# Two graph layers over 32 batches in raw Bass: software-pipelined five-engine schedule with split fp32r matmuls and hand-placed semaphores

A Trainium2 kernel in raw Bass, reviewed for correctness before it was run.

## The reference

~~~python
import numpy as np
import jax
import jax.numpy as jnp
def _softmax(x, axis=-1):
    return jax.nn.softmax(x, axis=axis)
def _gelu(x):
    return jax.nn.gelu(x, approximate=True)
def _silu(x):
    return jax.nn.silu(x)
def _sigmoid(x):
    return jax.nn.sigmoid(x)
def _layernorm(x, axis=-1, eps=1e-05):
    m = jnp.mean(x, axis=axis, keepdims=True)
    v = jnp.var(x, axis=axis, keepdims=True)
    return (x - m) / jnp.sqrt(v + eps)
def _scatter_add(tgt, idx, src, axis=0):
    return tgt.at[idx].add(src)
def _segment_sum(src, seg, n):
    return jax.ops.segment_sum(src, seg, n)
kernel_name = 'mk_adj_preln_d2_adj_r2_d39924'
def setup_inputs(seed: int=0):
    np.random.seed(seed)
    _w = jnp.asarray
    def _rec_inputs():
        import jax
        import jax.numpy as jnp
        _gk = jax.random.key(seed)
        x = -0.0003929 + 0.9999 * jax.random.normal(jax.random.fold_in(_gk, 1), (32, 256, 512), jnp.float32)
        _a = jax.random.bernoulli(jax.random.fold_in(_gk, 2), 0.015625, (256, 256))
        _a = jnp.logical_or(_a, jnp.swapaxes(_a, -1, -2))
        _a = jnp.logical_or(_a, jnp.eye(256, dtype=bool))
        _af = _a.astype(jnp.float32)
        _af = _af * jax.random.uniform(jax.random.fold_in(_gk, 3), (256, 256), jnp.float32, 0.05, 0.198159)
        adj = _af
        return (x, adj)
    x, adj = _rec_inputs()
    def _L0_gnn_setup():
        import jax, jax.numpy as jnp
        import numpy as np
        NEG_SLOPE = 0.01
        key = jax.random.key(seed)
        k1, k2, k3, k4, k5 = jax.random.split(key, 5)
        B, C, N, O = (32, 256, 512, 256)
        x = jax.random.normal(k1, (B, C, N), dtype=jnp.float32)
        wq = jax.random.normal(k2, (C,), dtype=jnp.float32) * (1.0 / np.sqrt(C))
        wk = jax.random.normal(k3, (C,), dtype=jnp.float32) * (1.0 / np.sqrt(C))
        wm = jax.random.normal(k4, (O, C), dtype=jnp.float32) * (1.0 / np.sqrt(C))
        bm = jax.random.normal(k5, (O,), dtype=jnp.float32) * 0.01
        return {'x': x, 'wq': wq, 'wk': wk, 'wm': wm, 'bm': bm}
    _L0_gnn_all = _L0_gnn_setup()
    _L0_gnn_in = {k: v for k, v in _L0_gnn_all.items() if k in ('wq', 'wk', 'bm')}
    del _L0_gnn_all
    def _L1_gnn_setup():
        import jax, jax.numpy as jnp
        import numpy as np
        EPS = 1e-08
        def _row_stochastic_causal(A, causal_mask):
            A = A * causal_mask
            deg = jnp.maximum(A.sum(axis=-1, keepdims=True), EPS)
            return A / deg
        key = jax.random.key(seed)
        k = jax.random.split(key, 5)
        B, N, D = (4, 1024, 512)
        s = 1.0 / np.sqrt(D)
        h = jax.random.normal(k[0], (B, N, D), dtype=jnp.float32)
        W_lang = jax.random.normal(k[1], (D, D), dtype=jnp.float32) * s
        W_grav = jax.random.normal(k[2], (D, D), dtype=jnp.float32) * s
        W_V = jax.random.normal(k[3], (D, D), dtype=jnp.float32) * s
        W_O = jax.random.normal(k[4], (D, D), dtype=jnp.float32) * s
        causal_mask = jnp.tril(jnp.ones((N, N), dtype=jnp.float32))
        gate_logit = jnp.zeros((), jnp.float32)
        log_sigma = jnp.zeros((), jnp.float32)
        return {'h': h, 'causal_mask': causal_mask, 'W_lang': W_lang, 'W_grav': W_grav, 'W_V': W_V, 'W_O': W_O, 'gate_logit': gate_logit, 'log_sigma': log_sigma}
    _L1_gnn_all = _L1_gnn_setup()
    _L1_gnn_in = {k: v for k, v in _L1_gnn_all.items() if k in ('W_lang', 'W_grav', 'W_V', 'W_O', 'gate_logit', 'log_sigma')}
    del _L1_gnn_all
    return {'x': x, 'adj': adj, 'L0_gnn_wq': _L0_gnn_in['wq'], 'L0_gnn_wk': _L0_gnn_in['wk'], 'L0_gnn_bm': _L0_gnn_in['bm'], 'L1_gnn_W_lang': _L1_gnn_in['W_lang'], 'L1_gnn_W_grav': _L1_gnn_in['W_grav'], 'L1_gnn_W_V': _L1_gnn_in['W_V'], 'L1_gnn_W_O': _L1_gnn_in['W_O'], 'L1_gnn_gate_logit': _L1_gnn_in['gate_logit'], 'L1_gnn_log_sigma': _L1_gnn_in['log_sigma']}
def reference(x, adj, L0_gnn_wq, L0_gnn_wk, L0_gnn_bm, L1_gnn_W_lang, L1_gnn_W_grav, L1_gnn_W_V, L1_gnn_W_O, L1_gnn_gate_logit, L1_gnn_log_sigma):
    import jax
    import jax.numpy as jnp
    def _L0_gnn_ref(x, wq, wk, wm, bm):
        import jax, jax.numpy as jnp
        import numpy as np
        NEG_SLOPE = 0.01
        q = jnp.einsum('c,bcn->bn', wq, x)
        k = jnp.einsum('c,bcn->bn', wk, x)
        scores = q[:, None, :] + k[:, :, None]
        scores = jnp.where(scores > 0, scores, NEG_SLOPE * scores)
        att = jax.nn.softmax(scores, axis=-1)
        agg = jnp.einsum('bcn,bmn->bcm', x, att)
        out = jnp.einsum('oc,bcm->bom', wm, agg) + bm[None, :, None]
        return jax.nn.relu(out)
    def _L1_gnn_ref(h, causal_mask, W_lang, W_grav, W_V, W_O, gate_logit, log_sigma):
        import jax, jax.numpy as jnp
        import numpy as np
        EPS = 1e-08
        def _row_stochastic_causal(A, causal_mask):
            A = A * causal_mask
            deg = jnp.maximum(A.sum(axis=-1, keepdims=True), EPS)
            return A / deg
        z_l = jnp.einsum('bnd,ed->bne', h, W_lang)
        z_g = jnp.einsum('bnd,ed->bne', h, W_grav)
        v = jnp.einsum('bnd,ed->bne', h, W_V)
        N = h.shape[-2]
        not_eye = 1.0 - jnp.eye(N, dtype=h.dtype)
        zn = z_l / jnp.maximum(jnp.linalg.norm(z_l, axis=-1, keepdims=True), EPS)
        A_l = jnp.maximum(jnp.einsum('bnd,bmd->bnm', zn, zn), 0.0) * not_eye
        sq = jnp.sum(z_g * z_g, axis=-1, keepdims=True)
        d2 = jnp.maximum(sq + jnp.swapaxes(sq, -1, -2) - 2.0 * jnp.einsum('bnd,bmd->bnm', z_g, z_g), 0.0)
        sigma = jnp.exp(log_sigma)
        A_g = jnp.exp(-d2 / (2.0 * sigma * sigma)) * not_eye
        K_l = _row_stochastic_causal(A_l, causal_mask)
        K_g = _row_stochastic_causal(A_g, causal_mask)
        w_l = jax.nn.sigmoid(gate_logit)
        K = w_l * K_l + (1.0 - w_l) * K_g
        out = jnp.einsum('bnm,bmd->bnd', K, v)
        return jnp.einsum('bnd,ed->bne', out, W_O)
    h = jnp.maximum(_layernorm(x, axis=-1), 0.0)
    x = x + _L0_gnn_ref(h, L0_gnn_wq, L0_gnn_wk, adj, L0_gnn_bm)
    h = jnp.maximum(_layernorm(x, axis=-1), 0.0)
    x = x + _L1_gnn_ref(h, adj, L1_gnn_W_lang, L1_gnn_W_grav, L1_gnn_W_V, L1_gnn_W_O, L1_gnn_gate_logit, L1_gnn_log_sigma)
    return x
_drawn_inputs = setup_inputs
def setup_inputs(seed=0):
    import zlib
    import numpy as np
    out = dict(_drawn_inputs(seed))
    spreads = {}
    factors = {'L0_gnn_wq': 8.0, 'L0_gnn_wk': 8.0, 'L0_gnn_bm': 6.6, 'L1_gnn_W_lang': 5.415}
    for name, (base, spread) in spreads.items():
        noise = np.random.default_rng([zlib.crc32(name.encode()), seed]).standard_normal(out[name].shape)
        drawn = base * np.exp(spread * noise) if base else spread * noise
        out[name] = jnp.asarray(drawn.astype(out[name].dtype))
    for name, factor in factors.items():
        out[name] = (out[name] * factor).astype(out[name].dtype)
    return out
~~~

## The kernel

A first version; none has passed the check yet.

The kernel runs both pre-norm graph layers for all 32 batches on one core, overlapping layer 1 of batch b with layer 0 of batch b+1 and the first norm of batch b+2. Matrix products use a high and a low fp32r part in three passes. The leaky-ReLU softmax is factored into row and column exponentials, and W_V and W_O are folded into one matrix beforehand. Dependencies are carried by counting semaphores, with rolled loops over batch pairs and the last two batches peeled.

~~~python
from collections import namedtuple
from contextlib import ExitStack
import concourse.bass as bass
from concourse import mybir
Batch = namedtuple("Batch", "n p half")
def after(b, k):
    return Batch(b.n + k, (b.p + k) % 2, b.half + (b.p + k) // 2)
def graph_layers_kernel(nc, x, adj, adj_wq_wk, bm, wl_t, wg_t, wv, wo_t, gate_logit, log_sigma, out):
    f32 = mybir.dt.float32
    f32r = mybir.dt.float32r
    ALU = mybir.AluOpType
    ACT = mybir.ActivationFunctionType
    AX_X = mybir.AxisListType.X
    B, C, N = x.shape
    P = 128
    RT = C // P
    FT = N // P
    CQ = C + 2
    LN_EPS = 1e-5
    DEG_EPS = 1e-8
    NORM_EPS = 1e-8
    SLOPE = 0.01
    SHIFT = 44.0
    T_MAX = 2 * SHIFT / (1 - SLOPE)
    x_v = x.rearrange("b (r p) n -> b p r n", p=P)
    out_v = out.rearrange("b (r p) n -> b p r n", p=P)
    ctx = ExitStack()
    with ctx:
        def sb(name, shape, dt=f32):
            return ctx.enter_context(nc.sbuf_tensor(name, shape, dt))
        def sem(name):
            return ctx.enter_context(nc.semaphore(name))
        ident = sb("ident", [P, P])
        ones_col = sb("ones_col", [P, 1])
        minus_half = sb("minus_half", [P, RT])
        neg_shift = sb("neg_shift", [P, 1])
        adj_off = sb("adj_off", [P, RT, C])
        bm_col = sb("bm_col", [P, RT])
        wcat = sb("wcat", [P, RT, CQ])
        wcat_hi = sb("wcat_hi", [P, RT, CQ], f32r)
        wcat_lo = sb("wcat_lo", [P, RT, CQ], f32r)
        stage_a = sb("stage_a", [P, FT, N])
        stage_b = sb("stage_b", [P, FT, N])
        wl_hi = sb("wl_hi", [P, FT, N], f32r)
        wl_lo = sb("wl_lo", [P, FT, N], f32r)
        wg_hi = sb("wg_hi", [P, FT, N], f32r)
        wg_lo = sb("wg_lo", [P, FT, N], f32r)
        m_hi = sb("m_hi", [P, FT, N], f32r)
        m_lo = sb("m_lo", [P, FT, N], f32r)
        gate_in = sb("gate_in", [P, 2])
        gate_exp = sb("gate_exp", [P, 2])
        gate_den = sb("gate_den", [P, 2])
        gate_inv = sb("gate_inv", [P, 2])
        xt = [sb(f"xt{p}", [P, RT, N]) for p in range(2)]
        x1 = [sb(f"x1_{p}", [P, RT, N]) for p in range(2)]
        stats = sb("stats", [P, 2, RT, 6])
        mean_var = sb("mean_var", [P, 2, RT, 2])
        var_eps = sb("var_eps", [P, 2, RT])
        rstd = sb("rstd", [P, 2, RT])
        shift = sb("shift", [P, 2, RT])
        h = sb("h", [P, RT, N])
        h_hi = sb("h_hi", [P, RT, N], f32r)
        h_lo = sb("h_lo", [P, RT, N], f32r)
        gt_hi = sb("gt_hi", [P, FT, C], f32r)
        gt_lo = sb("gt_lo", [P, FT, C], f32r)
        qk = sb("qk", [P, FT, 2])
        q_top = sb("q_top", [P, 1])
        q_max = sb("q_max", [P, 1])
        cols = sb("cols", [P, 2, FT])
        a_col = sb("a_col", [P, FT])
        b_col = sb("b_col", [P, FT])
        r_col = sb("r_col", [P, FT])
        r_row = sb("r_row", [P, N])
        pw = sb("pw", [P, FT, N])
        pw_hi = sb("pw_hi", [P, FT, N], f32r)
        pw_lo = sb("pw_lo", [P, FT, N], f32r)
        pair_sum = sb("pair_sum", [P, 2, N])
        pw_sum = sb("pw_sum", [P, N])
        rinv_col = sb("rinv_col", [P, FT])
        rinv_row = sb("rinv_row", [P, N])
        yn = sb("yn", [P, RT, N])
        h2 = sb("h2", [P, RT, N])
        h2t_hi = sb("h2t_hi", [P, FT, C], f32r)
        h2t_lo = sb("h2t_lo", [P, FT, C], f32r)
        zl_hi = sb("zl_hi", [P, FT, C], f32r)
        zl_lo = sb("zl_lo", [P, FT, C], f32r)
        zg_hi = sb("zg_hi", [P, FT, C], f32r)
        zg_lo = sb("zg_lo", [P, FT, C], f32r)
        v_hi = sb("v_hi", [P, RT, N], f32r)
        v_lo = sb("v_lo", [P, RT, N], f32r)
        diag = sb("diag", [P, 4, P])
        sq = sb("sq", [P, 2, RT])
        sq_guard = sb("sq_guard", [P, RT])
        rnorm = sb("rnorm", [P, RT])
        norm_row = sb("norm_row", [P, 2, C])
        al = sb("al", [P, RT, C])
        dist = sb("dist", [P, RT, C])
        ag = sb("ag", [P, RT, C])
        kl = sb("kl", [P, RT, C])
        kg = sb("kg", [P, RT, C])
        kmat = sb("kmat", [P, RT, C])
        row_sum = sb("row_sum", [P, 2, RT])
        deg_scale = sb("deg_scale", [P, 2, RT])
        gate_coef = sb("gate_coef", [P, 2, RT])
        deg = sb("deg", [P, 2, RT])
        deg_guard = sb("deg_guard", [P, 2, RT])
        deg_inv = sb("deg_inv", [P, 2, RT])
        row_coef = sb("row_coef", [P, 2, RT])
        kt_hi = sb("kt_hi", [P, RT, C], f32r)
        kt_lo = sb("kt_lo", [P, RT, C], f32r)
        bank = [ctx.enter_context(nc.psum_tensor(f"bank{i}", [P, 512], f32)) for i in range(8)]
        GT_BANK = [4, 2, 3, 4]
        M_BANK = [0, 1, 5, 6]
        SUM_BANK, ROW_BANK, GL_BANK, GG_BANK, KT_BANK = 4, 7, 5, 6, 4
        names = """weights_in adj_in small_in wlg_in wvo_in x_in0 x_in1 stored0 stored1
            ident_zero ident_done consts_done adj_off_done wcat_split gate_exp_done gate_den_done
            gate_inv_done gate_coef_done wlg_hi wlg_lo m_done m_hi_done m_lo_done stage_free
            stats1 aggr1 var1 rstd1 shift1 h_done h_hi_done h_lo_done
            gt_done gt_hi_done qk_done gt_lo_done q_top_done q_row_done q_max_done cols_done
            exps_done r_row_done r_copied pw_done pw_hi_done pw_lo_done pair_done sum_done
            y_done sums_done rinv_done rinv_row_done rinv_copied yn_done relu_done x1_done
            stats2 aggr2 var2 rstd2 shift2 h2_done h2t_done h2t_hi_done h2t_lo_done
            zl_done zl_hi_done zl_lo_done zg_done zg_hi_done zg_lo_done
            gl_done gg_done sq_done guard_done rnorm_done norm_row_done norm_copied
            al_done dist_done dist2_done ag_done kl_done kg_done scale_done deg_done
            deg_guard_done deg_inv_done row_coef_done kg_scaled_done k_done
            kt_done kt_hi_done kt_lo_done v_done v_hi_done v_lo_done out_done added""".split()
        s = namedtuple("Semaphores", names)(*[sem(n) for n in names])
        x_in = [s.x_in0, s.x_in1]
        stored = [s.stored0, s.stored1]
        block = ctx.enter_context(nc.Block())
        def f(t):
            return t.bitcast(f32)
        @block.sync
        def _(sp):
            def load_x(b):
                sp.dma_start(xt[b.p][:, :, :], x_v[b.n]).then_inc(x_in[b.p], 16)
            def load_next_x(b):
                sp.wait_ge(s.x1_done, RT * (b.n + 1))
                load_x(after(b, 2))
            def store(b):
                sp.wait_ge(s.added, RT * (b.n + 1))
                sp.dma_start(out_v[b.n], x1[b.p][:, :, :]).then_inc(stored[b.p], 16)
            load_x(Batch(0, 0, 0))
            sp.dma_start(wcat[:, :, :], adj_wq_wk.rearrange("(r p) o -> p r o", p=P)).then_inc(s.weights_in, 16)
            sp.dma_start(bm_col[:, :], bm.rearrange("(r p) -> p r", p=P),
                         allow_slow_non_contiguous=True).then_inc(s.small_in, 16)
            load_x(Batch(1, 1, 0))
            sp.dma_start(gate_in[:, 0:1], gate_logit.partition_broadcast(P)).then_inc(s.small_in, 16)
            sp.dma_start(gate_in[:, 1:2], log_sigma.partition_broadcast(P)).then_inc(s.small_in, 16)
            sp.dma_start(stage_a[:, :, :], wl_t.rearrange("(t p) e -> p t e", p=P)).then_inc(s.wlg_in, 16)
            sp.dma_start(stage_b[:, :, :], wg_t.rearrange("(t p) e -> p t e", p=P)).then_inc(s.wlg_in, 16)
            sp.dma_start(adj_off[:, :, :], adj.rearrange("(r p) m -> p r m", p=P)).then_inc(s.adj_in, 16)
            sp.wait_ge(s.wlg_lo, 2)
            sp.dma_start(stage_a[:, :, :], wv.rearrange("(t p) d -> p t d", p=P)).then_inc(s.wvo_in, 16)
            sp.dma_start(stage_b[:, :, :], wo_t.rearrange("(t p) e -> p t e", p=P)).then_inc(s.wvo_in, 16)
            load_next_x(Batch(0, 0, 0))
            with sp.Fori(0, (B - 4) // 2) as i:
                for k in (1, 2):
                    b = Batch(2 * i + k, k % 2, i + k // 2)
                    load_next_x(b)
                    store(after(b, -1))
            for n in range(B - 3, B):
                if n + 2 < B:
                    load_next_x(Batch(n, n % 2, n // 2))
                store(Batch(n - 1, (n - 1) % 2, (n - 1) // 2))
            store(Batch(B - 1, (B - 1) % 2, (B - 1) // 2))
            for p in range(2):
                sp.wait_ge(stored[p], 16 * (B // 2))
        def run_batches(eng, iteration):
            with eng.Fori(0, (B - 2) // 2) as i:
                for p in range(2):
                    iteration(Batch(2 * i + p, p, i), True, True)
            iteration(Batch(B - 2, 0, B // 2 - 1), True, False)
            iteration(Batch(B - 1, 1, B // 2 - 1), False, False)
        FIRST = Batch(0, 0, 0)
        @block.tensor
        def _(pe):
            def product(dst, pairs):
                last = None
                for n, (lh, ll, rh, rl) in enumerate(pairs):
                    nc.tensor.matmul(dst, lh, rh, start=(n == 0), stop=False)
                    nc.tensor.matmul(dst, lh, rl, start=False, stop=False)
                    last = nc.tensor.matmul(dst, ll, rh, start=False, stop=(n == len(pairs) - 1))
                return last
            def row_of(dst, col):
                return nc.tensor.matmul(dst, col.broadcast_to((P, P)), ident[:, :], is_transpose=True,
                                        start=True, stop=True)
            def adj_h(c):
                pe.wait_ge(s.h_hi_done, c.n + 1)
                pe.wait_ge(s.h_lo_done, c.n + 1)
                for j in range(FT):
                    if j == FT - 1:
                        pe.wait_ge(s.gt_lo_done, FT * c.n + 1)
                    js = slice(j * P, (j + 1) * P)
                    product(bank[GT_BANK[j]][:, 0:CQ],
                            [(h_hi[:, r, js], h_lo[:, r, js], wcat_hi[:, r, :], wcat_lo[:, r, :])
                             for r in range(RT)]).then_inc(s.gt_done, 1)
            def max_q(c):
                pe.wait_ge(s.q_top_done, c.n + 1)
                row_of(bank[ROW_BANK][:, 0:P], q_top[:, 0:1]).then_inc(s.q_row_done, 1)
            def rows_r(c):
                pe.wait_ge(s.exps_done, 3 * (c.n + 1))
                for j in range(FT):
                    last = row_of(bank[ROW_BANK][:, j * P:(j + 1) * P], r_col[:, j:j + 1])
                last.then_inc(s.r_row_done, 1)
            def weighted(c, r):
                for j in range(FT):
                    if r == 0:
                        pe.wait_ge(s.pw_hi_done, FT * c.n + j + 1)
                        pe.wait_ge(s.pw_lo_done, FT * c.n + j + 1)
                        if j == 0:
                            pe.wait_ge(s.gt_lo_done, FT * (c.n + 1))
                    rs = slice(r * P, (r + 1) * P)
                    dst = bank[2 + r][:, :]
                    nc.tensor.matmul(dst, gt_hi[:, j, rs], pw_hi[:, j, :], start=(j == 0), stop=False)
                    nc.tensor.matmul(dst, gt_hi[:, j, rs], pw_lo[:, j, :], start=False, stop=False)
                    last = nc.tensor.matmul(dst, gt_lo[:, j, rs], pw_hi[:, j, :], start=False, stop=(j == FT - 1))
                last.then_inc(s.y_done, 1)
            def column_sums(c):
                pe.wait_ge(s.sum_done, c.n + 1)
                for j in range(FT):
                    last = nc.tensor.matmul(bank[SUM_BANK][:, j:j + 1], pw_sum[:, j * P:(j + 1) * P],
                                            ones_col[:, :], start=True, stop=True)
                last.then_inc(s.sums_done, 1)
            def rows_rinv(c, norms_before):
                pe.wait_ge(s.rinv_done, c.n + 1)
                pe.wait_ge(s.r_copied, c.n + 1)
                if norms_before:
                    pe.wait_ge(s.norm_copied, c.n)
                for j in range(FT):
                    last = row_of(bank[ROW_BANK][:, j * P:(j + 1) * P], rinv_col[:, j:j + 1])
                last.then_inc(s.rinv_row_done, 1)
            def transpose_h2(c):
                pe.wait_ge(s.h2_done, RT * (c.n + 1))
                for half in range(2):
                    for t in range(2):
                        for r in range(RT):
                            d = 2 * half + t
                            last = nc.tensor.transpose(bank[2 + half][:, t * C + r * P:t * C + (r + 1) * P],
                                                       h2[:, r, d * P:(d + 1) * P], ident[:, :])
                    last.then_inc(s.h2t_done, 1)
            def project(b, w_hi, w_lo, done, tiles):
                for e in tiles:
                    es = slice(e * P, (e + 1) * P)
                    last = product(bank[e // 2][:, (e % 2) * C:(e % 2 + 1) * C],
                                   [(w_hi[:, d, es], w_lo[:, d, es], h2t_hi[:, d, :], h2t_lo[:, d, :])
                                    for d in range(FT)])
                last.then_inc(done, 1)
            def gram(b, z_hi, z_lo, where, done):
                for r in range(RT):
                    rs = slice(r * P, (r + 1) * P)
                    last = product(bank[where][:, r * C:(r + 1) * C],
                                   [(z_hi[:, e, rs], z_lo[:, e, rs], z_hi[:, e, :], z_lo[:, e, :])
                                    for e in range(FT)])
                last.then_inc(done, 1)
            def rows_norms(b):
                pe.wait_ge(s.rnorm_done, b.n + 1)
                for r in range(RT):
                    row_of(bank[ROW_BANK][:, r * P:(r + 1) * P], rnorm[:, r:r + 1])
                for r in range(RT):
                    last = row_of(bank[ROW_BANK][:, C + r * P:C + (r + 1) * P], sq[:, 1, r:r + 1])
                last.then_inc(s.norm_row_done, 1)
            def values(b, r):
                rs = slice(r * P, (r + 1) * P)
                product(bank[r][:, :], [(h2t_hi[:, d, rs], h2t_lo[:, d, rs], m_hi[:, d, :], m_lo[:, d, :])
                                        for d in range(FT)]).then_inc(s.v_done, 1)
            def transpose_k(b):
                pe.wait_ge(s.k_done, RT * (b.n + 1))
                for m in range(RT):
                    for r in range(RT):
                        last = nc.tensor.transpose(bank[KT_BANK][:, m * C + r * P:m * C + (r + 1) * P],
                                                   kmat[:, r, m * P:(m + 1) * P], ident[:, :])
                last.then_inc(s.kt_done, 1)
            def mix(b):
                pe.wait_ge(s.kt_lo_done, b.n + 1)
                pe.wait_ge(s.v_lo_done, RT * (b.n + 1))
                for r in range(RT):
                    rs = slice(r * P, (r + 1) * P)
                    product(bank[GL_BANK + r][:, :],
                            [(kt_hi[:, m, rs], kt_lo[:, m, rs], v_hi[:, m, :], v_lo[:, m, :])
                             for m in range(RT)]).then_inc(s.out_done, 1)
            pe.wait_ge(s.ident_done, 1)
            pe.wait_ge(s.consts_done, 2)
            pe.wait_ge(s.wcat_split, 2)
            adj_h(FIRST)
            max_q(FIRST)
            rows_r(FIRST)
            pe.wait_ge(s.wvo_in, 32)
            for d in range(FT):
                for k in range(FT):
                    last = nc.tensor.matmul(bank[M_BANK[d]][:, :], stage_a[:, k, d * P:(d + 1) * P],
                                            stage_b[:, k, :], start=(k == 0), stop=(k == FT - 1))
                last.then_inc(s.m_done, 1)
            weighted(FIRST, 0)
            column_sums(FIRST)
            weighted(FIRST, 1)
            rows_rinv(FIRST, False)
            pe.wait_ge(s.m_lo_done, FT)
            transpose_h2(FIRST)
            def iteration(b, layer0, _):
                c = after(b, 1)
                pe.wait_ge(s.h2t_hi_done, 2 * (b.n + 1))
                pe.wait_ge(s.h2t_lo_done, 2 * (b.n + 1))
                project(b, wl_hi, wl_lo, s.zl_done, (0, 1))
                project(b, wl_hi, wl_lo, s.zl_done, (2, 3))
                if layer0:
                    adj_h(c)
                pe.wait_ge(s.zl_lo_done, 2 * b.n + 1)
                project(b, wg_hi, wg_lo, s.zg_done, (0, 1))
                if layer0:
                    max_q(c)
                pe.wait_ge(s.zl_lo_done, 2 * b.n + 2)
                project(b, wg_hi, wg_lo, s.zg_done, (2, 3))
                if layer0:
                    rows_r(c)
                pe.wait_ge(s.added, RT * b.n)
                gram(b, zl_hi, zl_lo, GL_BANK, s.gl_done)
                pe.wait_ge(s.zg_lo_done, 2 * (b.n + 1))
                gram(b, zg_hi, zg_lo, GG_BANK, s.gg_done)
                if layer0:
                    weighted(c, 0)
                    column_sums(c)
                rows_norms(b)
                if layer0:
                    weighted(c, 1)
                    rows_rinv(c, True)
                values(b, 0)
                transpose_k(b)
                values(b, 1)
                if layer0:
                    transpose_h2(c)
                mix(b)
            run_batches(pe, iteration)
        @block.scalar
        def _(act):
            def normalised(b, src, done, which, ready):
                act.wait_ge(ready, b.n + 1)
                for r in range(RT):
                    nc.scalar.activation(done[0][:, r, :], src[:, r, :], ACT.Relu,
                                         bias=shift[:, which, r:r + 1],
                                         scale=rstd[:, which, r:r + 1]).then_inc(done[1], 1)
            def high_h(a):
                act.wait_ge(s.h_done, RT * (a.n + 1))
                nc.scalar.copy(h_hi[:, :, :], h[:, :, :]).then_inc(s.h_hi_done, 1)
            def high_gt(c):
                for j in range(FT):
                    act.wait_ge(s.gt_done, FT * c.n + j + 1)
                    nc.scalar.copy(gt_hi[:, j, :], bank[GT_BANK[j]][:, 0:C]).then_inc(s.gt_hi_done, 1)
            def exps(c):
                act.wait_ge(s.cols_done, 2 * (c.n + 1))
                nc.scalar.activation(r_col[:, :], cols[:, 1, :], ACT.Exp, bias=neg_shift[:, 0:1],
                                     scale=1 - SLOPE).then_inc(s.exps_done, 1)
                nc.scalar.activation(a_col[:, :], cols[:, 0, :], ACT.Exp).then_inc(s.exps_done, 1)
                nc.scalar.activation(b_col[:, :], cols[:, 0, :], ACT.Exp, bias=neg_shift[:, 0:1],
                                     scale=SLOPE).then_inc(s.exps_done, 1)
            def copy_r(c):
                act.wait_ge(s.r_row_done, c.n + 1)
                nc.scalar.copy(r_row[:, :], bank[ROW_BANK][:, :]).then_inc(s.r_copied, 1)
            def high_pw(c):
                for j in range(FT):
                    act.wait_ge(s.pw_done, FT * c.n + j + 1)
                    nc.scalar.copy(pw_hi[:, j, :], pw[:, j, :]).then_inc(s.pw_hi_done, 1)
            def copy_rinv(c):
                act.wait_ge(s.rinv_row_done, c.n + 1)
                nc.scalar.copy(rinv_row[:, :], bank[ROW_BANK][:, :]).then_inc(s.rinv_copied, 1)
            def relu_y(c):
                for r in range(RT):
                    act.wait_ge(s.yn_done, RT * c.n + r + 1)
                    nc.scalar.activation(yn[:, r, :], yn[:, r, :], ACT.Relu,
                                         bias=bm_col[:, r:r + 1]).then_inc(s.relu_done, 1)
            def high(wait_on, count, dst, src, done):
                act.wait_ge(wait_on, count)
                nc.scalar.copy(dst, src).then_inc(done, 1)
            def two_tiles(t, i):
                return t[:, 2 * i:2 * i + 2, :].rearrange("p t c -> p (t c)")
            def high_h2t(c):
                for i in range(2):
                    high(s.h2t_done, 2 * c.n + i + 1, two_tiles(h2t_hi, i), bank[2 + i][:, :], s.h2t_hi_done)
            act.wait_ge(s.consts_done, 2)
            act.wait_ge(s.weights_in, 16)
            nc.scalar.copy(wcat_hi[:, :, :], wcat[:, :, :]).then_inc(s.wcat_split, 1)
            normalised(FIRST, xt[0], (h, s.h_done), 0, s.shift1)
            high_h(FIRST)
            act.wait_ge(s.small_in, 48)
            nc.scalar.activation(gate_exp[:, 0:1], gate_in[:, 0:1], ACT.Exp, scale=-1.0).then_inc(s.gate_exp_done, 1)
            nc.scalar.activation(gate_exp[:, 1:2], gate_in[:, 1:2], ACT.Exp).then_inc(s.gate_exp_done, 1)
            high_gt(FIRST)
            exps(FIRST)
            copy_r(FIRST)
            act.wait_ge(s.wlg_in, 32)
            nc.scalar.copy(wl_hi[:, :, :], stage_a[:, :, :]).then_inc(s.wlg_hi, 1)
            nc.scalar.copy(wg_hi[:, :, :], stage_b[:, :, :]).then_inc(s.wlg_hi, 1)
            high_pw(FIRST)
            act.wait_ge(s.h_lo_done, 1)
            act.wait_ge(s.gt_done, FT)
            normalised(after(FIRST, 1), xt[1], (h, s.h_done), 0, s.shift1)
            high_h(after(FIRST, 1))
            for d in range(FT):
                high(s.m_done, d + 1, m_hi[:, d, :], bank[M_BANK[d]][:, :], s.m_hi_done)
            copy_rinv(FIRST)
            relu_y(FIRST)
            normalised(FIRST, x1[0], (h2, s.h2_done), 1, s.shift2)
            high_h2t(FIRST)
            def iteration(b, layer0, norm0):
                c, a = after(b, 1), after(b, 2)
                high(s.zl_done, 2 * b.n + 1, two_tiles(zl_hi, 0), bank[0][:, :], s.zl_hi_done)
                high(s.zl_done, 2 * b.n + 2, two_tiles(zl_hi, 1), bank[1][:, :], s.zl_hi_done)
                if layer0:
                    high_gt(c)
                if norm0:
                    normalised(a, xt[a.p], (h, s.h_done), 0, s.shift1)
                    high_h(a)
                high(s.zg_done, 2 * b.n + 1, two_tiles(zg_hi, 0), bank[0][:, :], s.zg_hi_done)
                if layer0:
                    exps(c)
                high(s.zg_done, 2 * b.n + 2, two_tiles(zg_hi, 1), bank[1][:, :], s.zg_hi_done)
                if layer0:
                    copy_r(c)
                    high_pw(c)
                high(s.norm_row_done, b.n + 1, norm_row[:, :, :].rearrange("p s c -> p (s c)"),
                     bank[ROW_BANK][:, :], s.norm_copied)
                if layer0:
                    copy_rinv(c)
                act.wait_ge(s.dist2_done, RT * (b.n + 1))
                nc.scalar.activation(ag[:, :, :], dist[:, :, :], ACT.Exp,
                                     scale=gate_inv[:, 1:2]).then_inc(s.ag_done, 1)
                if layer0:
                    relu_y(c)
                high(s.v_done, RT * b.n + 1, v_hi[:, 0, :], bank[0][:, :], s.v_hi_done)
                if layer0:
                    normalised(c, x1[c.p], (h2, s.h2_done), 1, s.shift2)
                high(s.kt_done, b.n + 1, kt_hi[:, :, :].rearrange("p r c -> p (r c)"), bank[KT_BANK][:, :],
                     s.kt_hi_done)
                high(s.v_done, RT * b.n + 2, v_hi[:, 1, :], bank[1][:, :], s.v_hi_done)
                if layer0:
                    high_h2t(c)
            run_batches(act, iteration)
        @block.gpsimd
        def _(pool):
            def power(dst, src, which, ready, count, done):
                pool.wait_ge(ready, count)
                nc.gpsimd.tensor_tensor(dst, src, minus_half[:, :], ALU.pow).then_inc(done, 1)
            def sum_pw(c):
                pool.wait_ge(s.pw_done, FT * (c.n + 1))
                nc.gpsimd.tensor_tensor(pair_sum[:, :, :], pw[:, 0:2, :], pw[:, 2:4, :], ALU.add).then_inc(s.pair_done, 1)
                pool.wait_ge(s.pair_done, c.n + 1)
                nc.gpsimd.tensor_tensor(pw_sum[:, :], pair_sum[:, 0, :], pair_sum[:, 1, :], ALU.add).then_inc(s.sum_done, 1)
            def residual(c, stored_before):
                if stored_before is not None:
                    pool.wait_ge(stored[c.p], stored_before)
                for r in range(RT):
                    pool.wait_ge(s.relu_done, RT * c.n + r + 1)
                    nc.gpsimd.tensor_tensor(x1[c.p][:, r, :], xt[c.p][:, r, :], yn[:, r, :], ALU.add).then_inc(s.x1_done, 1)
            nc.gpsimd.memset(minus_half[:, :], -0.5).then_inc(s.consts_done, 1)
            nc.gpsimd.memset(ident[:, :], 0.0).then_inc(s.ident_zero, 1)
            pool.wait_ge(s.ident_zero, 1)
            nc.gpsimd.affine_select(out=ident[:, :], in_=ident[:, :], compare_op=ALU.not_equal, fill=1.0, base=0,
                                    pattern=[[-1, P]], channel_multiplier=1).then_inc(s.ident_done, 1)
            pool.wait_ge(s.consts_done, 2)
            power(rstd[:, 0, :], var_eps[:, 0, :], 0, s.var1, 1, s.rstd1)
            pool.wait_ge(s.adj_in, 16)
            nc.gpsimd.affine_select(out=adj_off[:, :, :], in_=adj_off[:, :, :], compare_op=ALU.not_equal, fill=0.0,
                                    base=0, pattern=[[P, RT], [-1, C]], channel_multiplier=1).then_inc(s.adj_off_done, 1)
            power(rstd[:, 0, :], var_eps[:, 0, :], 0, s.var1, 2, s.rstd1)
            sum_pw(FIRST)
            residual(FIRST, None)
            power(rstd[:, 1, :], var_eps[:, 1, :], 0, s.var2, 1, s.rstd2)
            def iteration(b, layer0, norm0):
                c, a = after(b, 1), after(b, 2)
                if norm0:
                    power(rstd[:, 0, :], var_eps[:, 0, :], 0, s.var1, a.n + 1, s.rstd1)
                if layer0:
                    sum_pw(c)
                power(rnorm[:, :], sq_guard[:, :], 0, s.guard_done, b.n + 1, s.rnorm_done)
                if layer0:
                    residual(c, 16 * c.half)
                    power(rstd[:, 1, :], var_eps[:, 1, :], 0, s.var2, c.n + 1, s.rstd2)
            run_batches(pool, iteration)
        @block.vector
        def _(dve):
            def low(wait_on, count, dst, src, hi, done):
                dve.wait_ge(wait_on, count)
                nc.vector.tensor_tensor(dst, src, f(hi), ALU.subtract).then_inc(done, 1)
            def statistics(b, src, which, src_ready, counts, sems):
                stat_sem, aggr_sem, var_sem = sems
                for r in range(RT):
                    dve.wait_ge(src_ready, counts[r])
                    nc.vector.bn_stats(stats[:, which, r, :], src[:, r, :]).then_inc(stat_sem, 1)
                for r in range(RT):
                    dve.wait_ge(stat_sem, RT * b.n + r + 1)
                    nc.vector.bn_aggr(mean_var[:, which, r, :], stats[:, which, r, :]).then_inc(aggr_sem, 1)
                dve.wait_ge(aggr_sem, RT * (b.n + 1))
                nc.vector.tensor_scalar(var_eps[:, which, :], mean_var[:, which, :, 1], LN_EPS, None,
                                        ALU.add).then_inc(var_sem, 1)
            def statistics1(a):
                statistics(a, xt[a.p], 0, x_in[a.p], [16 * (a.half + 1)] * RT, (s.stats1, s.aggr1, s.var1))
            def statistics2(c):
                statistics(c, x1[c.p], 1, s.x1_done, [RT * c.n + r + 1 for r in range(RT)],
                           (s.stats2, s.aggr2, s.var2))
            def minus_mean_rstd(b, which, rstd_sem, shift_sem):
                dve.wait_ge(rstd_sem, b.n + 1)
                nc.vector.scalar_tensor_tensor(out=shift[:, which, :], in0=mean_var[:, which, :, 0], scalar=-1.0,
                                               in1=rstd[:, which, :], op0=ALU.mult, op1=ALU.mult).then_inc(shift_sem, 1)
            def low_gt(c):
                for j in range(FT):
                    dve.wait_ge(s.gt_hi_done, FT * c.n + j + 1)
                    nc.vector.tensor_copy(qk[:, j, :], bank[GT_BANK[j]][:, C:CQ]).then_inc(s.qk_done, 1)
                    nc.vector.tensor_tensor(gt_lo[:, j, :], bank[GT_BANK[j]][:, 0:C], f(gt_hi[:, j, :]),
                                            ALU.subtract).then_inc(s.gt_lo_done, 1)
                dve.wait_ge(s.qk_done, FT * (c.n + 1))
                nc.vector.reduce_max(q_top[:, :], qk[:, :, 0], AX_X).then_inc(s.q_top_done, 1)
            def columns(c):
                dve.wait_ge(s.q_row_done, c.n + 1)
                nc.vector.reduce_max(q_max[:, :], bank[ROW_BANK][:, 0:P], AX_X).then_inc(s.q_max_done, 1)
                dve.wait_ge(s.q_max_done, c.n + 1)
                nc.vector.tensor_scalar(cols[:, 1, :], qk[:, :, 1], q_max[:, 0:1], T_MAX, ALU.add,
                                        ALU.min).then_inc(s.cols_done, 1)
                nc.vector.tensor_scalar(cols[:, 0, :], qk[:, :, 0], q_max[:, 0:1], None,
                                        ALU.subtract).then_inc(s.cols_done, 1)
            def weights_p(c):
                dve.wait_ge(s.r_copied, c.n + 1)
                dve.wait_ge(s.exps_done, 3 * (c.n + 1))
                for j in range(FT):
                    nc.vector.tensor_scalar(pw[:, j, :], r_row[:, :], a_col[:, j:j + 1], b_col[:, j:j + 1],
                                            ALU.mult, ALU.max).then_inc(s.pw_done, 1)
            def low_p(c):
                for j in range(FT):
                    low(s.pw_hi_done, FT * c.n + j + 1, pw_lo[:, j, :], pw[:, j, :], pw_hi[:, j, :], s.pw_lo_done)
            def invert_sums(c):
                dve.wait_ge(s.sums_done, c.n + 1)
                nc.vector.reciprocal(rinv_col[:, :], bank[SUM_BANK][:, 0:FT]).then_inc(s.rinv_done, 1)
            def normalise_y(c):
                dve.wait_ge(s.rinv_copied, c.n + 1)
                for r in range(RT):
                    dve.wait_ge(s.y_done, RT * c.n + r + 1)
                    nc.vector.tensor_tensor(yn[:, r, :], bank[2 + r][:, :], rinv_row[:, :], ALU.mult).then_inc(s.yn_done, 1)
            def two_tiles(t, i):
                return t[:, 2 * i:2 * i + 2, :].rearrange("p t c -> p (t c)")
            def low_h2t(c):
                for i in range(2):
                    low(s.h2t_hi_done, 2 * c.n + i + 1, two_tiles(h2t_lo, i), bank[2 + i][:, :],
                        two_tiles(h2t_hi, i), s.h2t_lo_done)
            def squared_norms(b):
                for g, (where, ready) in enumerate(((GL_BANK, s.gl_done), (GG_BANK, s.gg_done))):
                    dve.wait_ge(ready, b.n + 1)
                    for r in range(RT):
                        at = r * C + r * P
                        nc.vector.tensor_tensor_reduce(
                            out=diag[:, 2 * g + r, :], in0=bank[where][:, at:at + P], in1=ident[:, :], scale=1.0,
                            scalar=0.0, op0=ALU.mult, op1=ALU.add, accum_out=sq[:, g, r:r + 1]).then_inc(s.sq_done, 1)
                    if g == 0:
                        dve.wait_ge(s.sq_done, 4 * b.n + RT)
                        nc.vector.tensor_scalar(sq_guard[:, :], sq[:, 0, :], NORM_EPS * NORM_EPS, None,
                                                ALU.max).then_inc(s.guard_done, 1)
            def kernels(b):
                dve.wait_ge(s.norm_copied, b.n + 1)
                dve.wait_ge(s.sq_done, 4 * (b.n + 1))
                gg = bank[GG_BANK][:, :].rearrange("p (r c) -> p r c", r=RT)
                gl = bank[GL_BANK][:, :].rearrange("p (r c) -> p r c", r=RT)
                nc.vector.scalar_tensor_tensor(
                    out=dist[:, :, :], in0=gg, scalar=-2.0, in1=norm_row[:, 1:2, :].broadcast_to((P, RT, C)),
                    op0=ALU.mult, op1=ALU.add).then_inc(s.dist_done, 1)
                nc.vector.scalar_tensor_tensor(
                    out=al[:, :, :], in0=gl, scalar=0.0, in1=norm_row[:, 0:1, :].broadcast_to((P, RT, C)),
                    op0=ALU.max, op1=ALU.mult).then_inc(s.al_done, 1)
                dve.wait_ge(s.dist_done, b.n + 1)
                for r in range(RT):
                    nc.vector.tensor_scalar(dist[:, r, :], dist[:, r, :], sq[:, 1, r:r + 1], 0.0, ALU.add,
                                            ALU.max).then_inc(s.dist2_done, 1)
            def masked(b, src, ready, count, dst, g, done):
                dve.wait_ge(ready, count)
                for r in range(RT):
                    nc.vector.tensor_tensor_reduce(
                        out=dst[:, r, :], in0=src[:, r, :], in1=adj_off[:, r, :], scale=1.0, scalar=0.0,
                        op0=ALU.mult, op1=ALU.add, accum_out=row_sum[:, g, r:r + 1]).then_inc(done, 1)
            def row_scales(b):
                nc.vector.tensor_copy(deg_scale[:, 0, :], rnorm[:, :]).then_inc(s.scale_done, 1)
                nc.vector.tensor_scalar(gate_coef[:, 0, :], rnorm[:, :], gate_inv[:, 0:1], None,
                                        ALU.mult).then_inc(s.scale_done, 1)
            def combine(b):
                dve.wait_ge(s.kl_done, RT * (b.n + 1))
                dve.wait_ge(s.kg_done, RT * (b.n + 1))
                dve.wait_ge(s.scale_done, 2 * (b.n + 1))
                nc.vector.tensor_tensor(deg[:, :, :], row_sum[:, :, :], deg_scale[:, :, :], ALU.mult).then_inc(s.deg_done, 1)
                dve.wait_ge(s.deg_done, b.n + 1)
                nc.vector.tensor_scalar(deg_guard[:, :, :], deg[:, :, :], DEG_EPS, None, ALU.max).then_inc(s.deg_guard_done, 1)
                dve.wait_ge(s.deg_guard_done, b.n + 1)
                nc.vector.reciprocal(deg_inv[:, :, :], deg_guard[:, :, :]).then_inc(s.deg_inv_done, 1)
                dve.wait_ge(s.deg_inv_done, b.n + 1)
                nc.vector.tensor_tensor(row_coef[:, :, :], deg_inv[:, :, :], gate_coef[:, :, :], ALU.mult).then_inc(s.row_coef_done, 1)
                dve.wait_ge(s.row_coef_done, b.n + 1)
                for r in range(RT):
                    nc.vector.tensor_scalar(dist[:, r, :], kg[:, r, :], row_coef[:, 1, r:r + 1], None,
                                            ALU.mult).then_inc(s.kg_scaled_done, 1)
                for r in range(RT):
                    dve.wait_ge(s.kg_scaled_done, RT * b.n + r + 1)
                    nc.vector.scalar_tensor_tensor(
                        out=kmat[:, r, :], in0=kl[:, r, :], scalar=row_coef[:, 0, r:r + 1], in1=dist[:, r, :],
                        op0=ALU.mult, op1=ALU.add).then_inc(s.k_done, 1)
            def low_v(b, r):
                low(s.v_hi_done, RT * b.n + r + 1, v_lo[:, r, :], bank[r][:, :], v_hi[:, r, :], s.v_lo_done)
            def low_kt(b):
                low(s.kt_hi_done, b.n + 1, kt_lo[:, :, :].rearrange("p r c -> p (r c)"), bank[KT_BANK][:, :],
                    kt_hi[:, :, :].rearrange("p r c -> p (r c)"), s.kt_lo_done)
            def add_result(b):
                for r in range(RT):
                    dve.wait_ge(s.out_done, RT * b.n + r + 1)
                    nc.vector.tensor_tensor(x1[b.p][:, r, :], bank[GL_BANK + r][:, :], x1[b.p][:, r, :],
                                            ALU.add).then_inc(s.added, 1)
            nc.vector.memset(neg_shift[:, :], -SHIFT)
            nc.vector.memset(deg_scale[:, 1, :], 1.0)
            nc.vector.memset(ones_col[:, :], 1.0).then_inc(s.consts_done, 1)
            dve.wait_ge(s.consts_done, 2)
            statistics1(FIRST)
            low(s.wcat_split, 1, wcat_lo[:, :, :], wcat[:, :, :], wcat_hi[:, :, :], s.wcat_split)
            minus_mean_rstd(FIRST, 0, s.rstd1, s.shift1)
            low(s.h_hi_done, 1, h_lo[:, :, :], h[:, :, :], h_hi[:, :, :], s.h_lo_done)
            dve.wait_ge(s.gate_exp_done, 2)
            nc.vector.tensor_scalar(gate_den[:, 0:1], gate_exp[:, 0:1], 1.0, None, ALU.add).then_inc(s.gate_den_done, 1)
            nc.vector.tensor_scalar(gate_den[:, 1:2], gate_exp[:, 1:2], gate_exp[:, 1:2], -2.0, ALU.mult,
                                    ALU.mult).then_inc(s.gate_den_done, 1)
            dve.wait_ge(s.gate_den_done, 2)
            nc.vector.reciprocal(gate_inv[:, :], gate_den[:, :]).then_inc(s.gate_inv_done, 1)
            dve.wait_ge(s.gate_inv_done, 1)
            for r in range(RT):
                nc.vector.tensor_scalar(gate_coef[:, 1, r:r + 1], gate_inv[:, 0:1], -1.0, 1.0, ALU.mult,
                                        ALU.add).then_inc(s.gate_coef_done, 1)
            low_gt(FIRST)
            columns(FIRST)
            low(s.wlg_hi, 1, wl_lo[:, :, :], stage_a[:, :, :], wl_hi[:, :, :], s.wlg_lo)
            low(s.wlg_hi, 2, wg_lo[:, :, :], stage_b[:, :, :], wg_hi[:, :, :], s.wlg_lo)
            weights_p(FIRST)
            low_p(FIRST)
            statistics1(after(FIRST, 1))
            minus_mean_rstd(after(FIRST, 1), 0, s.rstd1, s.shift1)
            low(s.h_hi_done, 2, h_lo[:, :, :], h[:, :, :], h_hi[:, :, :], s.h_lo_done)
            for d in range(FT):
                low(s.m_hi_done, d + 1, m_lo[:, d, :], bank[M_BANK[d]][:, :], m_hi[:, d, :], s.m_lo_done)
            invert_sums(FIRST)
            normalise_y(FIRST)
            statistics2(FIRST)
            minus_mean_rstd(FIRST, 1, s.rstd2, s.shift2)
            low_h2t(FIRST)
            dve.wait_ge(s.adj_off_done, 1)
            dve.wait_ge(s.gate_coef_done, 2)
            def iteration(b, layer0, norm0):
                c, a = after(b, 1), after(b, 2)
                if norm0:
                    statistics1(a)
                low(s.zl_hi_done, 2 * b.n + 1, two_tiles(zl_lo, 0), bank[0][:, :], two_tiles(zl_hi, 0), s.zl_lo_done)
                if norm0:
                    minus_mean_rstd(a, 0, s.rstd1, s.shift1)
                low(s.zl_hi_done, 2 * b.n + 2, two_tiles(zl_lo, 1), bank[1][:, :], two_tiles(zl_hi, 1), s.zl_lo_done)
                if layer0:
                    low_gt(c)
                if norm0:
                    low(s.h_hi_done, a.n + 1, h_lo[:, :, :], h[:, :, :], h_hi[:, :, :], s.h_lo_done)
                low(s.zg_hi_done, 2 * b.n + 1, two_tiles(zg_lo, 0), bank[0][:, :], two_tiles(zg_hi, 0), s.zg_lo_done)
                if layer0:
                    columns(c)
                low(s.zg_hi_done, 2 * b.n + 2, two_tiles(zg_lo, 1), bank[1][:, :], two_tiles(zg_hi, 1), s.zg_lo_done)
                if layer0:
                    weights_p(c)
                    low_p(c)
                squared_norms(b)
                if layer0:
                    invert_sums(c)
                kernels(b)
                if layer0:
                    normalise_y(c)
                masked(b, al, s.al_done, b.n + 1, kl, 0, s.kl_done)
                row_scales(b)
                masked(b, ag, s.ag_done, b.n + 1, kg, 1, s.kg_done)
                if layer0:
                    statistics2(c)
                combine(b)
                if layer0:
                    minus_mean_rstd(c, 1, s.rstd2, s.shift2)
                low_v(b, 0)
                low_kt(b)
                low_v(b, 1)
                if layer0:
                    low_h2t(c)
                add_result(b)
            run_batches(dve, iteration)
def kernel(**inputs):
    import numpy as np
    import concourse.bacc as bacc
    from concourse import mybir as mb
    from concourse.bass_utils import run_bass_kernel_spmd
    given = {name: np.asarray(a) for name, a in inputs.items()}
    laid = {
        "x": given["x"],
        "adj": given["adj"],
        "adj_wq_wk": np.concatenate([given["adj"].T, given["L0_gnn_wq"][:, None], given["L0_gnn_wk"][:, None]], axis=1),
        "bm": given["L0_gnn_bm"],
        "wl_t": given["L1_gnn_W_lang"].T,
        "wg_t": given["L1_gnn_W_grav"].T,
        "wv": given["L1_gnn_W_V"],
        "wo_t": given["L1_gnn_W_O"].T,
        "gate_logit": given["L1_gnn_gate_logit"].reshape(1),
        "log_sigma": given["L1_gnn_log_sigma"].reshape(1),
    }
    nc = bacc.Bacc("TRN2", target_bir_lowering=False, num_devices=1)
    arrays, args = {}, []
    for name, a in laid.items():
        arrays[f"in_{name}"] = np.ascontiguousarray(a)
        args.append(nc.dram_tensor(f"in_{name}", a.shape, mb.dt.from_np(a.dtype), kind="ExternalInput").ap())
    args.append(nc.dram_tensor("out_x", given["x"].shape, mb.dt.float32, kind="ExternalOutput").ap())
    graph_layers_kernel(nc, *args)
    r = run_bass_kernel_spmd(nc, [arrays], core_ids=[0])
    return r.results[0]["out_x"]
~~~

## The check

The check is the build for the chip, then a run in the instruction-level simulator with its race detector on. The run must end, and the outputs must be finite and agree with the reference within bounds. The ways it can end:

A. it passes
B. a data race: two accesses to the same memory (SBUF, PSUM or DRAM) that nothing orders, a PSUM bank conflict among them
C. a semaphore race: a wait that different increments can meet, or an increment or clear that is not ordered with a wait and can change what the wait sees
D. deadlock or hang: instructions wait on each other for ever, whether the build finds the cycle, the simulator stops, or the run times out
E. NaN or inf turns up in an output or on the way
F. wrong values: finite, but they differ from the reference by more than the check allows
G. a read of memory that was never written or still holds another tile's data, or an access out of bounds
H. the build refuses the kernel: no space, an operand or instruction that the hardware rules do not allow, or a check of the builder such as low-precision accumulation
I. the chip stops the program with an error

## The review, before the run

**Space.** The SBUF tensors add up to about 207.9 kB per partition. The Trainium skill's SBUF page gives about 208 KiB (212,992 bytes) usable, so they fit with roughly 5 kB left. Eight 2 KiB banks fill PSUM exactly. There are 99 semaphores, against the 256 on the core, of which some are reserved.

**SP and DMA counts.** Loads cover batches 0 to 31 and stores cover 0 to 31. `load_next_x` waits `x1_done >= RT*(n+1)`, after the last read of that `xt`. `residual` waits `stored[c.p] >= 16*c.half`, which is the store of batch c-2. Only one DMA per parity semaphore is in flight. `small_in` (48), `wlg_in` and `wvo_in` (32) are waited only at their full totals. Safe.

**Shared semaphores.** `consts_done` has two producers, and every waiter needs 2. On `wcat_split`, DVE waits for ACT's 1 before adding its own. Safe.

**PSUM banks.**
- Banks 0/1: `project` for zl follows `mix(b-1)`, which waited `v_lo_done`; zg waits `zl_lo_done`; `values` follows the `zg_lo_done` wait. Safe.
- Banks 2/3: h2t reads are waited at the top of the iteration, G reads by `gt_lo_done`, and y reads through `h2_done`. Safe.
- Bank 4: the j=3 reuse waits `gt_lo_done >= FT*c.n+1`; the sums are released by `rinv_done` and K^T by `kt_lo_done`. Safe.
- Banks 5/6: `gram` waits `added >= RT*b.n`, and `mix` comes behind `kt_lo_done`. Safe.
- Bank 7: the max-q row, r rows, norms and 1/sum rows are each released before the next write, through `exps_done`, `pw_hi_done`, `norm_copied`, or DVE order after `rinv_copied`. Safe.
- Accumulation groups on PE are never interleaved within a bank. Safe.

**SBUF reuse.** h, h_hi/lo, gt, pw, pw_sum, r_row, yn, h2, h2t, z, kmat and x1 each have a chain from last reader to next writer. For example, `high_h(a)` follows ACT's waits on all four `gt_done` of c. Same-engine read-after-write on DVE has explicit waits.

**Deadlock.** The five program orders for one iteration give an acyclic wait graph. The peeled batches B-2 and B-1 drop matching pieces on every engine.

**Numerics.** `pw = max(r*a, b)` is exp(leaky) divided by a per-column factor. Its exponents stay within ±44 where it matters, and b is at least about e^-45, so the sums are nonzero. The degree guard covers an underflowed `ag`. The index layouts for `adj.T`, M and K^T check out.

**The squared norms.** The place of least trust is `rows_norms`. PE reads two operands there: `rnorm[:, r:r + 1]` and then `sq[:, 1, r:r + 1]`. The only wait in front is `pe.wait_ge(s.rnorm_done, b.n + 1)`.

`rnorm_done` comes from Pool, which waited `guard_done`. DVE raises `guard_done` inside `if g == 0`, directly after the two reductions into `sq[:, 0, :]`. The reductions that write `sq[:, 1, :]` come later in the DVE stream, after `dve.wait_ge(ready, b.n + 1)` on `gg_done`. They raise `sq_done` to 4(b+1), and only DVE itself waits for that, in `kernels`.

PE's other DVE-derived waits before this point (among them `pw_lo_done`, `gt_lo_done`, `zg_lo_done`) all belong to instructions earlier in DVE's stream than `squared_norms`. `sum_done` comes from Pool ahead of `rnorm`. So nothing orders DVE's write of `sq[:, 1, :]` before PE's read.

In time it probably comes out right. `weighted(c, 0)` is twelve 512-column matmuls, about 2.6 µs by the skill's TensorE page, while the two 128-wide reductions are short. The values may therefore match, and a stale or never-written read is less likely than a report. A detector that follows semaphores sees an unordered write and read in the first trip. A wait on `sq_done >= 4*(b.n+1)` in `rows_norms` would close it.

**Residual doubt.** Builder rules for the stride-0 stationary operand, fp32r operands and Pool `pow` cannot be confirmed from the code alone.

A 0.05, B 0.75, C 0.02, D 0.03, E 0.01, F 0.03, G 0.02, H 0.08, I 0.01

Forecast: B.

## The result

The version failed with a data race.

~~~text
RaceCondition: Single-core race (core 0)
READ(sq) without proper synchronization with prior op WRITE(sq) which is DVE instruction #97, but this READ is only synchronized with DVE instructions through #96.
Prior Instruction I-1993 : DVE TENSOR_TENSOR_REDUCE wait:S[gg_done]>=R[DVE_tmp_1928] out=[dt.float32@diag_set+256:[[512, 128], [1, 128]], dt.float32@sq_set+2:[[4, 128], [1, 1]]] in=[dt.float32@bank6_set:[[512, 128], [1, 128]], dt.float32@ident_set:[[128, 128], [1, 128]], 0, 1] isa_opcode=174 verify=True op_name=TENSOR_TENSOR_REDUCE rd1_en=True subdim=0 shape=CustomDveShape.TTSS imm2=0.0 row=1 perf_max=0 stateful=False 
Current Instruction I-481 :  PE Matmult out=[dt.float32@bank7_set+256:[[512, 128], [1, 128]]] in=[dt.float32@ident_set:[[128, 128], [1, 128]], dt.float32@sq_set+2:[[4, 128], [0, 128]]] start_tensor_calc=True stop_tensor_calc=True is_transpose=True tile_size=(128, 128) tile_position=(0, 0) 
~~~

## The repair

A later version passed the same check. Against the failing version:

~~~diff
--- before.py
+++ after.py
@@ -256,6 +256,7 @@
                 last.then_inc(done, 1)
             def rows_norms(b):
                 pe.wait_ge(s.rnorm_done, b.n + 1)
+                pe.wait_ge(s.sq_done, 4 * (b.n + 1))
                 for r in range(RT):
                     row_of(bank[ROW_BANK][:, r * P:(r + 1) * P], rnorm[:, r:r + 1])
                 for r in range(RT):
@@ -482,22 +483,25 @@
             def low(wait_on, count, dst, src, hi, done):
                 dve.wait_ge(wait_on, count)
                 nc.vector.tensor_tensor(dst, src, f(hi), ALU.subtract).then_inc(done, 1)
-            def statistics(b, src, which, src_ready, counts, sems):
-                stat_sem, aggr_sem, var_sem = sems
+            def statistics(b, src, which, src_ready, counts, stat_sem):
                 for r in range(RT):
                     dve.wait_ge(src_ready, counts[r])
                     nc.vector.bn_stats(stats[:, which, r, :], src[:, r, :]).then_inc(stat_sem, 1)
-                for r in range(RT):
-                    dve.wait_ge(stat_sem, RT * b.n + r + 1)
+                dve.wait_ge(stat_sem, RT * (b.n + 1))
+            def aggregate(b, which, aggr_sem, var_sem):
+                for r in range(RT):
                     nc.vector.bn_aggr(mean_var[:, which, r, :], stats[:, which, r, :]).then_inc(aggr_sem, 1)
                 dve.wait_ge(aggr_sem, RT * (b.n + 1))
                 nc.vector.tensor_scalar(var_eps[:, which, :], mean_var[:, which, :, 1], LN_EPS, None,
                                         ALU.add).then_inc(var_sem, 1)
             def statistics1(a):
-                statistics(a, xt[a.p], 0, x_in[a.p], [16 * (a.half + 1)] * RT, (s.stats1, s.aggr1, s.var1))
+                statistics(a, xt[a.p], 0, x_in[a.p], [16 * (a.half + 1)] * RT, s.stats1)
+            def aggregate1(a):
+                aggregate(a, 0, s.aggr1, s.var1)
             def statistics2(c):
-                statistics(c, x1[c.p], 1, s.x1_done, [RT * c.n + r + 1 for r in range(RT)],
-                           (s.stats2, s.aggr2, s.var2))
+                statistics(c, x1[c.p], 1, s.x1_done, [RT * c.n + r + 1 for r in range(RT)], s.stats2)
+            def aggregate2(c):
+                aggregate(c, 1, s.aggr2, s.var2)
             def minus_mean_rstd(b, which, rstd_sem, shift_sem):
                 dve.wait_ge(rstd_sem, b.n + 1)
                 nc.vector.scalar_tensor_tensor(out=shift[:, which, :], in0=mean_var[:, which, :, 0], scalar=-1.0,
@@ -613,6 +617,7 @@
             nc.vector.memset(ones_col[:, :], 1.0).then_inc(s.consts_done, 1)
             dve.wait_ge(s.consts_done, 2)
             statistics1(FIRST)
+            aggregate1(FIRST)
             low(s.wcat_split, 1, wcat_lo[:, :, :], wcat[:, :, :], wcat_hi[:, :, :], s.wcat_split)
             minus_mean_rstd(FIRST, 0, s.rstd1, s.shift1)
             low(s.h_hi_done, 1, h_lo[:, :, :], h[:, :, :], h_hi[:, :, :], s.h_lo_done)
@@ -633,6 +638,7 @@
             weights_p(FIRST)
             low_p(FIRST)
             statistics1(after(FIRST, 1))
+            aggregate1(after(FIRST, 1))
             minus_mean_rstd(after(FIRST, 1), 0, s.rstd1, s.shift1)
             low(s.h_hi_done, 2, h_lo[:, :, :], h[:, :, :], h_hi[:, :, :], s.h_lo_done)
             for d in range(FT):
@@ -640,6 +646,7 @@
             invert_sums(FIRST)
             normalise_y(FIRST)
             statistics2(FIRST)
+            aggregate2(FIRST)
             minus_mean_rstd(FIRST, 1, s.rstd2, s.shift2)
             low_h2t(FIRST)
             dve.wait_ge(s.adj_off_done, 1)
@@ -650,6 +657,7 @@
                     statistics1(a)
                 low(s.zl_hi_done, 2 * b.n + 1, two_tiles(zl_lo, 0), bank[0][:, :], two_tiles(zl_hi, 0), s.zl_lo_done)
                 if norm0:
+                    aggregate1(a)
                     minus_mean_rstd(a, 0, s.rstd1, s.shift1)
                 low(s.zl_hi_done, 2 * b.n + 2, two_tiles(zl_lo, 1), bank[1][:, :], two_tiles(zl_hi, 1), s.zl_lo_done)
                 if layer0:
@@ -670,10 +678,12 @@
                 if layer0:
                     normalise_y(c)
                 masked(b, al, s.al_done, b.n + 1, kl, 0, s.kl_done)
+                masked(b, ag, s.ag_done, b.n + 1, kg, 1, s.kg_done)
+                if layer0:
+                    statistics2(c)
                 row_scales(b)
-                masked(b, ag, s.ag_done, b.n + 1, kg, 1, s.kg_done)
-                if layer0:
-                    statistics2(c)
+                if layer0:
+                    aggregate2(c)
                 combine(b)
                 if layer0:
                     minus_mean_rstd(c, 1, s.rstd2, s.shift2)
~~~

## Which parts matter

Each of these was run through the same check:

- only the part of the repair at lines 259 to 259 (from `for r in range(RT):`) of the failing version: passed the check

## Why

**The fault.** `rows_norms(b)` makes PE read two small tensors that become ready at different times, but it waits only for the earlier one:

- `pe.wait_ge(s.rnorm_done, b.n + 1)` stands alone in front.
- The first loop reads `rnorm[:, r:r + 1]`.
- The second loop reads `sq[:, 1, r:r + 1]`.

**What the wait carries.** Pool raises `rnorm_done` after waiting for `guard_done`. DVE raises `guard_done` in `squared_norms`, under `if g == 0:`, right after the two reductions into `sq[:, 0, :]`. Only then does DVE wait for `gg_done` and write `sq[:, 1, :]`. The chain DVE to Pool to PE therefore ends just before the write that matters. PE's other waits before this point that lead back to DVE (among them `zg_lo_done`, `pw_lo_done`, `gt_lo_done`, and `sum_done` through Pool) go back to still earlier DVE instructions.

**The message, decoded.**
- `sq` is `[P, 2, RT]` with RT = 2, so `sq_set+2` is g = 1, r = 0.
- `bank7_set+256` is `bank[ROW_BANK][:, C + r * P:...]` with C = 256 and r = 0, so the reader is the first transpose of the second loop.
- `diag_set+256` is `diag[:, 2 * g + r, :]` with index 2. The input is `bank6_set` and the wait is on `gg_done`. The writer is thus the g = 1, r = 0 reduction.
- DVE #96 is the last ordered instruction. Directly before that reduction in DVE's stream stands the `sq_guard` operation that raises `guard_done`, which fits.

Counting DVE's data instructions from the top (60 before the loop, 34 more before this reduction) makes it the 95th, in the first half of the first trip. An iteration has 70, so the next such reduction would be the 165th. The printed #97 therefore points to batch 0. The difference of two depends on the tool's numbering, which is not shown.

**The repair.** One line removes it: `pe.wait_ge(s.sq_done, 4 * (b.n + 1))`. DVE is the only producer of `sq_done` and adds four per batch, so that value means all four reductions up to batch b are complete. The part inserted at line 259 passed the check alone.

This is a cure, because PE now really waits for the data. It closes no cycle: `gg_done` is raised earlier in PE's stream, and DVE reaches these reductions before `kernels`, its first wait that needs `rows_norms(b)`. The reverse hazard was already covered. DVE's writes to `sq` for batch b+1 come after `kernels(b)` has waited for `norm_copied`, which ACT raises only after PE's reads.

**Unrelated lines.** Splitting `statistics` into `statistics` and `aggregate`, and moving `row_scales` behind the second `masked` call, only reorder DVE work and merge the two `stat_sem` waits into one. The run of the single part shows that the pass does not need them. Whether they change the run time is not shown.

**Not settled.** Whether the failing version would have given wrong numbers with the detector off was not run.

## On a chip

Yes, the hazard is real on a chip: by the Trainium skill's "Trainium Architecture — The Big Picture", engines run separate instruction streams and only semaphores order them, so PE may read the previous batch's `sq[:, 1, :]`, or unwritten bytes in the first batch. The code makes it look likeliest in the last batch, where `layer0` is False and only the wait for `rnorm_done` and the two `rnorm` transposes stand between the second `gram` and the read. Whether an output would leave its bounds was not run.

## The review in hindsight

The review was right, and it named the reader and the writer that the tool reported, and the missing wait. The deciding step was to list both operands of `rows_norms` and trace `rnorm_done` back through Pool to the exact DVE instruction that starts the chain: "DVE raises `guard_done` inside `if g == 0`, directly after the two reductions into `sq[:, 0, :]`". The fix it proposed is the line that passed alone.

One step was weak: "In time it probably comes out right. `weighted(c, 0)` is twelve 512-column matmuls". That cushion sits under `if layer0:`. The last call, `iteration(Batch(B - 1, 1, B // 2 - 1), False, False)`, skips it along with `column_sums`, so there PE can go from the second `gram` almost straight to the read. The 2.6 µs also applies a matmul spacing measured for bf16 to fp32r operands. The finding of an unordered write and read did not depend on either, but the comfort about values did.

## What to carry to other kernels

When one instruction sequence reads several small tensors, write down for each operand the last instruction that writes it, and check that a wait covers that very instruction. A semaphore that passes through a third engine orders nothing that the first engine does after the instruction whose increment started the chain, even if the same engine writes the other half of the same tensor a moment later. Where a peeled iteration drops work, do not count on that work to separate a writer from a reader.
